# A change to a kernel

A Trainium2 kernel in raw Bass. Each change is traced through the code before it is run; then its result is given, and at the end why.

## The inputs

From the reference program:

~~~python
kernel_name = 'mk_vit_tower_d1_tok_img768_r4_e5d518'
~~~

The reference program's inputs, by name, type and shape:

~~~text
x: float32 [16, 2, 128, 128]
L0_tok_proj_w: float32 [192, 512]
L0_tok_proj_b: float32 [192]
L0_tok_pos_emb: float32 [1, 64, 192]
L0_attn_in_proj_w: float32 [768, 192]
L0_attn_conv_w: float32 [384, 1, 4]
L0_attn_conv_b: float32 [384]
L0_attn_x_proj_w: float32 [80, 384]
L0_attn_dt_proj_w: float32 [384, 48]
L0_attn_dt_proj_b: float32 [384]
L0_attn_A_log: float32 [384, 16]
L0_attn_D: float32 [384]
L0_attn_out_proj_w: float32 [192, 384]
L0_attn_alpha: float32 [384]
L0_attn_feature_gating: float32 [384]
L0_ffn_gate_w: float32 [8, 192]
L0_ffn_w1: float32 [8, 512, 192]
L0_ffn_w2: float32 [8, 192, 512]
L0_ffn_w3: float32 [8, 512, 192]
L0_ffn_ws1: float32 [512, 192]
L0_ffn_ws2: float32 [192, 512]
L0_ffn_ws3: float32 [512, 192]
~~~

## The kernel

This version passes the check below. Parts that the changes do not touch are left out, as marked.

~~~python
import numpy as np
import concourse.bass as bass
import concourse.mybir as mybir
from concourse.alu_op_type import AluOpType as ALU
from contextlib import ExitStack
F32 = mybir.dt.float32
F32R = mybir.dt.float32r
I32 = mybir.dt.int32
U32 = mybir.dt.uint32
ACT = mybir.ActivationFunctionType
AX = mybir.AxisListType
B, C_IN, IMG, PATCH = 16, 2, 128, 16
S = (IMG // PATCH) ** 2
D = 192
DA, DB = 128, D - 128
PD = C_IN * PATCH * PATCH
PK = PD // 128
T = B * S
TT = T // 128
G = 2
GT = T // G
GB = B // G
TPG = TT // G
I = 384
IC = I // 128
N = 16
# ... lines 27 to 29 left out
NB = N // NQ
PAIRS = TPG // 2
SLICES = NB * PAIRS
UNIT = 2 * NQ * 128
# ... lines 34 to 39 stand in the diff
HC = HID // 128
SLOT_TILES = (2 * T + E * 127) // 128
TILES = TT + SLOT_TILES
ROW = 2 * DA + 4
FIRST_EXPERT, WEIGHT, TOKEN = 2 * DA, 2 * DA + 1, 2 * DA + 3
# ... lines 45 to 47 left out
def program(nc, xT_d, projT_d, projb_d, pos_d, inT_d, par_d, xpT_d, dtT_d, outT_d, gateT_d, w13T_d, w2T_d, out_d):
    ctx = ExitStack()
    with ctx:
        def sb(name, shape, dt=F32):
            return ctx.enter_context(nc.sbuf_tensor(name, shape, dt))
        def sem(name):
            return ctx.enter_context(nc.semaphore(name))
        c_d = nc.dram_tensor("c_scratch", [G, NB, TPG, NQ, 128], F32).ap()
        rows_d = nc.dram_tensor("rows_scratch", [SLOT_TILES * 128, ROW], F32).ap()
        front_at = -(-nc.sbuf_base // 32) * 32
        sb("front_memory", [128, 3584])
        at = [front_at]
        def place(name, shape, dt=F32):
            size = -(-4 * int(np.prod(shape[1:])) // 32) * 32
            t = nc.alloc_sbuf_tensor_at(name, shape, dt, offset=at[0])
            at[0] += size
            return t
# ... lines 65 to 68 left out
        dtT = place("dtT", [R, I])
        posb = place("posb", [128, D])
# ... lines 71 to 77 stand in the diff
        sb("late_memory", [128, LATE])
        at[0] = late_at
        steps_and_inputs = place("dt_uT", [128, G, 2, IC, GT])
# ... lines 81 to 90 left out
        at[0] = late_at
        w13 = place("w13", [128, E + 1, 3, 2 * HID], F32R)
        assert at[0] == w13_end
        w13_raw = []
        for e in range(E + 1):
            at[0] = late_at + 4 * W13 * e + 4 * 2 * HID
# ... lines 97 to 103 stand in the diff
        te = place("te", [128, SLOT_TILES], I32)
        info = place("info", [128, SLOT_TILES, ROW - 2 * DA])
# ... lines 106 to 113 left out
        outT = sb("outT", [128, IC, D])
# ... lines 115 to 117 left out
        ones = sb("ones", [128, 128])
        before = sb("before", [128, 128])
        iota_i = sb("iota_i", [128, SLOT_TILES], I32)
# ... lines 121 to 126 stand in the diff
        mv = sb("mv", [128, TT, 2])
        veps = sb("veps", [128, TT])
        rstd = sb("rstd", [128, TT])
        xnT = sb("xnT", [128, 2, T])
# ... lines 131 to 138 stand in the diff
        ixf = place("ixf", [128, 2, TT])
        hot = place("hot", [128, 2, TT, E])
        mcum = place("mcum", [128, E, TT + 1])
# ... lines 142 to 153 left out
        sg = sb("sg", [128, G, IC, GT])
        msum = sb("msum", [128, E, TT + 1])
        same_expert = sb("same_expert", [128, E, TT + 1])
        token_i = sb("token_i", [128, TT + 1], I32)
        at[0] = sg_at
# ... lines 159 to 166 left out
        ps = ctx.enter_context(nc.psum_tensor("ps", [128, 8, 512], F32))
# ... lines 168 to 173 left out
        ld_w2s = sem("ld_w2s")
        raw_ld = [sem(f"raw_ld{v}") for v in range(2 * (E + 1))]
        high_ok = sem("high_ok")
        low_ok = sem("low_ok")
# ... lines 178 to 181 left out
        consts_ok = sem("consts_ok")
        patch_mm = sem("patch_mm")
        h0_ok = sem("h0_ok")
        aggr_ok = sem("aggr_ok")
        rstd_ok = sem("rstd_ok")
        xn_ok = sem("xn_ok")
        ends_ok = sem("ends_ok")
        xn_tr = sem("xn_tr")
        xnT_ok = sem("xnT_ok")
        in_mm = sem("in_mm")
        pads_ok = sem("pads_ok")
        hidden_ok = sem("hidden_ok")
# ... lines 194 to 217 left out
        dbu_mm = sem("dbu_mm")
        scan_ok = sem("scan_ok")
        cs_ok = sem("cs_ok")
        nsum_mm = sem("nsum_mm")
        yT_ok = sem("yT_ok")
        ysum_mm = sem("ysum_mm")
        y_ok = sem("y_ok")
        op_mm = sem("op_mm")
        h1_ok = sem("h1_ok")
        zero_ok = sem("zero_ok")
# ... lines 228 to 233 stand in the diff
        rank_mm = sem("rank_mm")
# ... lines 235 to 239 left out
        x_high_ok = sem("x_high_ok")
        x_low_ok = sem("x_low_ok")
        up_a = sem("up_a")
        up_c = sem("up_c")
        sa_ok = sem("sa_ok")
        hm_ok = sem("hm_ok")
# ... lines 246 to 252 left out
        token_ok = sem("token_ok")
# ... lines 254 to 261 stand in the diff
        def of_unit(n):
            return n // (IC * SLICES), n // SLICES % IC, n % SLICES
# ... lines 264 to 267 left out
        def yT(z):
# ... lines 269 to 317 stand in the diff
                    step(j * 2 + s, s % 2, False)
            for s in range(TILES - 2, TILES + 1):
                step(s, s % 2, True)
        @block.sync
        def _(sp):
            xT_v = xT_d.rearrange("(k p) t -> p k t", p=128)
            for t in range(TPG):
                sp.dma_start(xT[:, :, 128 * t:128 * (t + 1)], xT_v[:, :, 128 * t:128 * (t + 1)]).then_inc(ld_x[t], 16)
            sp.dma_start(xT[:, :, GT:T], xT_v[:, :, GT:T]).then_inc(ld_x[TPG], 16)
            def load_half(v):
                e, half = HALVES[v]
                if half == 0:
                    sp.dma_start(w13_raw[e][:, 0, :], w13T_d[e, 0:DA, :]).then_inc(raw_ld[v], 16)
                else:
                    for rows in (slice(0, DB), slice(DB, 128)):
                        sp.dma_start(w13_raw[e][rows, 1, :], w13T_d[e, DA:D, :]).then_inc(raw_ld[v], 16)
# ... lines 334 to 354 left out
            def load_w2(e):
                sp.dma_start(w2[:, e, :].rearrange("p (c d) -> p c d", c=HC),
                             w2T_d[e].rearrange("(c p) d -> p c d", p=128)).then_inc(ld_w2 if e else ld_w2s, 16)
            LAST = UNITS - SLICES
            sp.wait_ge(dbu_mm, IC * SLICES)
            sp.wait_ge(u_ok, G * IC)
            for v in range(IN_SCAN):
                load_half(v)
# ... lines 363 to 394 stand in the diff
            def store_shared(n):
                sp.wait_ge(ysb_ok, n + 1)
                sp.dma_start(sum_v[n], ysb[:, n % 2, :]).then_inc(y_st[n % 2], 16)
# ... lines 398 to 400 left out
            sp.wait_ge(scat_st, 16 * 2 * TT)
# ... lines 402 to 413 left out
            sp.wait_ge(sum_st, 16 * SLOT_TILES)
# ... lines 415 to 420 stand in the diff
            g, i, s = of_unit(n)
            pool.wait_ge(scan_ok, n + 1)
            if i == 0 and s % PAIRS == 0:
                pool.wait_ge(c_ld[s // PAIRS], 16 * (g + 1))
            pool.tensor_tensor(states[:, n % SLOTS, :], states[:, n % SLOTS, :], c_all[:, s, :],
                               ALU.mult).then_inc(cs_ok, 1)
        def inputs_of(eng, g, i):
            eng.wait_ge(dt_ok, IC * g + i + 1)
            end = dt[:, g, i, S - 1::S]
# ... lines 430 to 433 left out
        def _(pool):
            link = [0]
            def chain(ins):
                link[0] += 1
                ins.then_inc(pool_c, 1)
                pool.wait_ge(pool_c, link[0])
# ... lines 440 to 463 left out
            for n in range(UNITS):
# ... lines 465 to 467 left out
                if n in (36, 38):
                    pool.wait_ge(cs_ok, n + 1)
                    low_part(pool, (n - 36) // 2)
                    pool.wait_ge(low_ok, (n - 34) // 2)
# ... lines 472 to 484 stand in the diff
                    pool.indirect_dma_start(
                        out=rows_d, out_offset=bass.IndirectOffsetOnAxis(ap=pos_i[:, k, t:t + 1], axis=0),
                        in_=xn[:, t, :], in_offset=None).then_inc(scat_st, 16)
            def add_result(n, s, r):
                pool.tensor_copy(token_r[:, r:r + 1], token[:, n]).then_inc(token_ok, 1)
                pool.wait_ge(ysb_ok, s + 1)
                wait(pool, sum_st, s * 16 + 16 * -TT)
# ... lines 492 to 502 left out
                    add_result(bass.ds(j * 2 + n, 1), j * 2 + (n + TT), n % 2)
# ... lines 504 to 512 stand in the diff
        def _(act):
            link = [0]
            def chain(ins):
                link[0] += 1
                ins.then_inc(act_c, 1)
                act.wait_ge(act_c, link[0])
# ... lines 519 to 531 left out
            for z in range(0, SLOT_TILES, 4):
                end = min(z + 4, SLOT_TILES)
# ... lines 534 to 590 left out
            def y_transposed(z):
                act.wait_ge(nsum_mm, SLICES * (z + 1))
                if z >= 2:
                    act.wait_ge(ysum_mm, z - 1)
                act.activation(yT(z), summed_banks(z), ACT.Copy).then_inc(yT_ok, 1)
# ... lines 596 to 624 left out
            for k in range(4, G * IC * NB):
# ... lines 626 to 646 left out
                if k == 18:
                    act.wait_ge(dbu_mm, IC * SLICES)
                    for v in range(IN_SCAN):
                        high_part(act, v)
                if k == 18:
                    act.wait_ge(hidden_ok, 4 * IC)
                    act.activation(sg[:, 1, :, :], sg[:, 1, :, :], ACT.Silu).then_inc(hidden_ok, 1)
# ... lines 654 to 665 stand in the diff
                act.activation(xs_high[:, r, :, :], source, ACT.Copy).then_inc(x_high_ok, 1)
            def silu(s, r):
                act.wait_ge(up_a, s + 1)
                wait(act, hm_ok, s - 1)
                act.activation(sa[:, r, :], ps[:, r, :], ACT.Silu).then_inc(sa_ok, 1)
            def h_copy(s, r):
                act.wait_ge(hm_tr, s + 1)
# ... lines 673 to 688 stand in the diff
            link = [0]
            def chain(ins):
                link[0] += 1
                ins.then_inc(dve_c, 1)
                dve.wait_ge(dve_c, link[0])
# ... lines 694 to 696 left out
            def moments(g, added):
                tiles = range(TPG * g, TPG * (g + 1))
# ... lines 699 to 703 left out
            def summed_rows(g, add, added, last_norm=None):
                tiles = range(TPG * g, TPG * (g + 1))
                for t in tiles:
                    add(t)
                    if t > tiles[0]:
                        statistics(t - 1, added)
                    if last_norm and t == tiles[last_norm[1]]:
                        normed(last_norm[0])
                moments(g, added)
            def normed(n):
                dve.wait_ge(rstd_ok, n + 1)
                for t in range(TPG * (n % G), TPG * (n % G) + TPG):
                    dve.tensor_scalar(xn[:, t, 0:D], h0[:, t, :], mv[:, t, 0:1], rstd[:, t:t + 1],
                                      ALU.subtract, ALU.mult).then_inc(xn_ok, 1)
                if n >= G:
                    dve.wait_ge(xn_ok, TPG * (n + 1))
                    tiles = slice(TPG * (n % G), TPG * (n % G) + TPG)
                    dve.tensor_copy(xn[:, tiles, D:2 * DA], xn[:, tiles, DA:D]).then_inc(ends_ok, 1)
# ... lines 722 to 777 left out
            def scanned(n):
# ... lines 779 to 782 left out
                dve.tensor_tensor_scan(
                    states[:, n % SLOTS, :], decays[:, n // PAIRS % DBUF, n % PAIRS, :, :, :].rearrange("p q n s -> p (q n s)"),
                    unit_banks(n).rearrange("p b n -> p (b n)"), 0.0, ALU.mult, ALU.add).then_inc(scan_ok, 1)
            def gated_sum(z):
                g, i = z // IC, z % IC
                dve.wait_ge(ysum_mm, z + 1)
                dve.wait_ge(gate_ok, g + 1)
                dve.tensor_tensor(sg[:, g, i, :], ps[:, YBANK, :], sg[:, g, i, :], ALU.mult).then_inc(y_ok, 1)
# ... lines 791 to 796 stand in the diff
                if n in (2, 4):
# ... lines 798 to 800 left out
                if n == 8:
# ... lines 802 to 808 stand in the diff
                if n in (35, 37, 39):
# ... lines 810 to 838 stand in the diff
                    hot[:, :, :, :].rearrange("p k t e -> p (k t) e"),
                    iota[:, 0:E].unsqueeze(1).to_broadcast([128, 2 * TT, E]),
                    ixf[:, :, :].rearrange("p k t -> p (k t)").unsqueeze(2).to_broadcast([128, 2 * TT, E]),
                    ALU.is_equal))
                chain(dve.tensor_tensor(msum[:, :, 1:].rearrange("p e t -> p t e"), hot[:, 0, :, :], hot[:, 1, :, :],
                                        ALU.add))
                dve.tensor_tensor_scan(mcum[:, :, :].rearrange("p e t -> p (e t)"),
                                       same_expert[:, :, :].rearrange("p e t -> p (e t)"),
# ... lines 847 to 860 stand in the diff
                dve.tensor_copy(rank[:, :, :], ranks[:, :, 0:TT].rearrange("p e t -> p t e"))
                chain(dve.tensor_copy(cnt[:, :], ranks[:, :, TT]))
                gt_v = gt[:, :].rearrange("p (e k) -> p e k", k=TT)
                chain(dve.tensor_tensor(gt_v, cnt[:, :].unsqueeze(2).to_broadcast([128, E, TT]),
                                        steps[:, :].unsqueeze(1).to_broadcast([128, E, TT]), ALU.is_gt))
                chain(dve.tensor_reduce(ntile[:, :], gt_v, AX.X, ALU.add))
                chain(dve.tensor_tensor_scan(tend[:, :], ones[:, 0:E], ntile[:, :], 0.0, ALU.mult, ALU.add))
                chain(dve.tensor_tensor(base[:, :], tend[:, :], ntile[:, :], ALU.subtract))
            def slots():
                chain(dve.tensor_scalar(base[:, :], base[:, :], 128.0, None, ALU.mult))
                chain(dve.tensor_tensor(rank[:, :, :], rank[:, :, :],
                                        base[:, :].unsqueeze(1).to_broadcast([128, TT, E]), ALU.add))
                for k in range(2):
                    last = dve.tensor_tensor(hot[:, k, :, :], hot[:, k, :, :], rank[:, :, :], ALU.mult)
                chain(last)
                chain(dve.tensor_reduce(posf[:, :, :], hot[:, :, :, :], AX.X, ALU.add))
                dve.tensor_copy(pos_i[:, :, :], posf[:, :, :]).then_inc(pos_ok, 1)
            def tile_experts():
                chain(dve.tensor_tensor(tcmp[:, :, :], iota[:, :].unsqueeze(2).to_broadcast([128, SLOT_TILES, E]),
                                        tend[:, :].unsqueeze(1).to_broadcast([128, SLOT_TILES, E]), ALU.is_ge))
                chain(dve.tensor_reduce(tef[:, :], tcmp[:, :, :], AX.X, ALU.add))
                chain(dve.tensor_scalar(tef[:, :], tef[:, :], float(E - 1), None, ALU.min))
                dve.tensor_copy(te[:, :], tef[:, :]).then_inc(te_ok, 1)
            def slot_weights():
# ... lines 885 to 893 left out
                dve.tensor_tensor(weight[:, :], chosen[:, 0, :], chosen[:, 1, :], ALU.add).then_inc(slots_ok, 1)
                dve.wait_ge(slots_ok, 1)
                for r in range(2):
                    dve.wait_ge(y_st[r], 16 * TT // 2)
# ... lines 898 to 904 stand in the diff
                                  ALU.subtract).then_inc(x_low_ok, 1)
            def gated(s, r):
                dve.wait_ge(up_c, s + 1)
                dve.wait_ge(sa_ok, s + 1)
                dve.tensor_tensor(hm[:, r, :], ps[:, 2 + r, :], sa[:, r, :], ALU.mult).then_inc(hm_ok, 1)
            def result(s, r):
                dve.wait_ge(down_mm, s + 1)
                if isinstance(s, int) and s < TT:
                    wait(dve, y_st[r], 16 * (s // 2))
                    dve.tensor_tensor(ysb[:, r, :], ps[:, 6 + r, 0:D], h0[:, s, :], ALU.add).then_inc(ysb_ok, 1)
                    return
                if not isinstance(s, int) or s >= TT + 2:
                    dve.wait_ge(sum_st, s * 16 + -16 * (TT + 1))
                n = slice(s - TT, s - TT + 1) if isinstance(s, int) else bass.ds(s + -TT, 1)
# ... lines 919 to 931 stand in the diff
            def transposes(n):
                g = n % G
# ... lines 934 to 940 stand in the diff
                    pe.wait_ge(xn_ok, TPG * n + q + 1)
                    pe.transpose(ps[:, banks[0], 128 * q:128 * (q + 1)], xn[:, TPG * g + q, 0:DA], ident[:, :])
                if n >= G:
                    pe.wait_ge(ends_ok, n - G + 1)
                for q in range(TPG):
                    last = pe.transpose(ps[0:end, banks[1], 128 * q:128 * (q + 1)], xn[:, TPG * g + q, DA:DA + end],
                                        ident[:, :])
                last.then_inc(xn_tr, 1)
# ... lines 949 to 1048 left out
            def summed(n):
                z, s = n // SLICES, n % SLICES
                pe.wait_ge(cs_ok, n + 1)
                if s == 0:
                    if z >= 2:
                        pe.wait_ge(yT_ok, z - 1)
                    else:
                        pe.wait_ge(uT_ok, 1) if z == 0 else pe.wait_ge(hidden_ok, 2 * IC + 1)
                for q in range(2):
                    t = 2 * (s % PAIRS) + q
                    for c in range(NQ):
                        at_state = (q * NQ + c) * 128
                        last = pe.matmul(summed_banks(z)[:, 128 * t:128 * (t + 1)],
                                         states[:, n % SLOTS, at_state:at_state + 128], ident[:, :],
# ... lines 1063 to 1091 stand in the diff
                if n in (34, 36, 38, 40):
                    output((n - 34) // 2)
# ... lines 1094 to 1105 left out
                if n in (26, 28, 30):
                    if n == 26:
# ... lines 1108 to 1121 stand in the diff
            def x_transposes(s, r):
                if isinstance(s, int) and s < TT:
                    return
                pe.wait_ge(xs_ld[r], s * 8 + (16 - 8 * r - 8 * TT))
                pe.wait_ge(x_low_ok, s)
                pe.transpose(ps[:, 4, 0:128], xs[:, r, 0:DA], ident[:, :])
                pe.transpose(ps[:, 4, 128:256], xs[:, r, DA:], ident[:, :]).then_inc(xs_tr, 1)
            def expert(weights, s):
                if isinstance(s, int) and s < TT:
# ... lines 1131 to 1150 stand in the diff
                for c in range(HC):
                    last = pe.transpose(ps[:, 5, 128 * c:128 * (c + 1)], hm[:, r, 128 * c:128 * (c + 1)], ident[:, :])
                last.then_inc(hm_tr, 1)
# ... lines 1154 to 1161 stand in the diff
                for c in range(HC):
# ... lines 1163 to 1193 stand in the diff
           L0_attn_x_proj_w, L0_attn_dt_proj_w, L0_attn_dt_proj_b, L0_attn_A_log, L0_attn_D, L0_attn_out_proj_w,
# ... lines 1195 to 1229 left out
~~~

## The check

Each version is built for the chip and then run in the instruction-level simulator with its race detector on. The run must end, and the outputs must be finite and agree with the reference within bounds. A version can fail by a data race, a semaphore race, a deadlock, NaN or inf, wrong values, a read of memory that it has not written, or a refusal by the build. The simulator fills memory that was never written with NaN and refuses most reads of bytes that still belong to an earlier tile.

## Change 1, to the kernel above

~~~diff
--- before.py
+++ after.py
@@ -34,6 +34,7 @@
 UNITS = G * IC * SLICES
 ROW_B, ROW_C, XP = 64, 96, 112
 SLOTS, DBUF = 4, 3
+STAGED = 3
 POOL_SLICES = 5
 E = 8
 HID = 512
@@ -71,7 +72,9 @@
         projb = place("projb", [128, D])
         assert at[0] <= front_at + 4 * 3584
         at[0] = front_at
-        ends_high = place("ends_high", [128, 2, 2 * HID], F32R)
+        ends_high = place("ends_high", [128, STAGED, 2 * HID], F32R)
+        xs_high = place("xs_high", [128, 2, 2, 128], F32R)
+        assert at[0] <= front_at + 4 * 3584
         W13 = 3 * 2 * HID
         LATE = 37376
         late_at = -(-nc.sbuf_base // 32) * 32
@@ -97,7 +100,6 @@
             w13_raw.append(place(f"w13_raw{e}", [128, 2, 2 * HID]))
         w2 = place("w2", [128, E + 1, HC * D])
         xs = place("xs", [128, 2, 2 * DA])
-        xs_high = place("xs_high", [128, 2, 2, 128], F32R)
         xs_low = place("xs_low", [128, 2, 2, 128], F32R)
         ysb = place("ysb", [128, 2, D])
         tef = place("tef", [128, SLOT_TILES])
@@ -121,6 +123,7 @@
         iota = sb("iota", [128, SLOT_TILES])
         steps = sb("steps", [128, TT])
         neghalf = sb("neghalf", [128, TPG])
+        negmean = sb("negmean", [128, TPG])
         h0 = sb("h0", [128, TT, D])
         xn = sb("xn", [128, TT, ROW])
         stats = sb("stats", [128, TT, 6])
@@ -131,8 +134,8 @@
         ssm_at = -(-nc.sbuf_base // 32) * 32
         ssm = sb("ssm", [XP, G, GT])
         at[0] = ssm_at
-        lg = place("lg", [128, TT, E])
-        sc = place("sc", [128, TT, E])
+        lg = place("lg", [128, TT, E + 2])
+        sc = place("sc", [128, TT, E + 2])
         red = place("red", [128, 4, TT])
         m8 = place("m8", [128, TT, 8])
         ix = place("ix", [128, TT, 8], U32)
@@ -228,6 +231,8 @@
         zero_st = sem("zero_st")
         ids_ok = sem("ids_ok")
         lg_mm = sem("lg_mm")
+        lg_ok = sem("lg_ok")
+        top_ok = sem("top_ok")
         lmax_ok = sem("lmax_ok")
         lexp_ok = sem("lexp_ok")
         mcum_ok = sem("mcum_ok")
@@ -254,8 +259,10 @@
         add_start = sem("add_start")
         spare_st = sem("spare_st")
         sum_st = sem("sum_st")
+        def pair_bank(p):
+            return ps[:, 2 * p + 1, 0:2 * D].rearrange("p (q d) -> p q d", q=2)
         def with_output_bank(t):
-            return ps[:, YBANK if t > TPG and t % 2 else FBANK, 0:D]
+            return ps[:, FBANK, 0:D] if t < TPG else pair_bank((t - TPG) // 2)[:, t % 2, :]
         ORDER = [(0, 0), (0, 1), (0, 2), (1, 0), (1, 1), (1, 2), (0, 3), (0, 4), (0, 5), (1, 3), (1, 4), (1, 5)]
         PROJ_BANK = [4, 5, 6, 7, 4, 5, 5, 6, 7, 7, 7, 7]
         YBANK, FBANK = 6, 7
@@ -269,49 +276,53 @@
             return xnT[:, z % 2, GT * (z // IC):GT * (z // IC + 1)]
         rows_v = rows_d.rearrange("(s p) d -> s p d", p=128)
         sum_v = out_d.rearrange("(s p) d -> s p d", p=128)
-        HALVES = [(0, 0), (0, 1), (1, 0), (2, 0), (2, 1), (3, 0), (3, 1), (1, 1)] + [
-            (e, half) for e in range(4, E + 1) for half in range(2)]
-        IN_SCAN, BY_POOL = 2, 10
+        HALVES = [(0, 0), (0, 1), (8, 0), (1, 0), (2, 0), (2, 1), (3, 0), (3, 1), (4, 1), (1, 1), (4, 0), (5, 0),
+                  (5, 1), (6, 0), (6, 1), (7, 0), (7, 1), (8, 1)]
+        IN_SCAN, BY_POOL = 2, 5
         ENDS = [v for v in range(len(HALVES)) if HALVES[v][1]]
         def converted_at(s):
-            first = IN_SCAN + 2 * (s + 1)
-            return range(first, min(first + 2, len(HALVES))) if s >= -1 else range(0)
+            first = CONVERTED + 2 * (s - FIRST_STEP)
+            return range(first, min(first + 2, len(HALVES)))
         def low_at(s):
-            first = BY_POOL + 2 * (s - 3)
-            return range(first, min(first + 2, len(HALVES))) if s >= 3 else range(0)
+            first = BY_POOL + 1 + 2 * (s - FIRST_STEP)
+            return range(first, min(first + 2, len(HALVES)))
         def high_part(act, v):
             e, half = HALVES[v]
             act.wait_ge(raw_ld[v], 16 * (1 + half))
             if half == 0:
                 act.activation(w13[:, e, 0, :], w13_raw[e][:, 0, :], ACT.Copy).then_inc(high_ok, 1)
                 return
-            slot = ENDS.index(v) % 2
-            if ENDS.index(v) >= 2:
-                act.wait_ge(low_ok, ENDS[ENDS.index(v) - 2] + 1)
+            slot = ENDS.index(v) % STAGED
+            if ENDS.index(v) >= STAGED:
+                act.wait_ge(low_ok, ENDS[ENDS.index(v) - STAGED] + 1)
             act.activation(ends_high[DB:, slot, :], w13_raw[e][DB:, 1, :], ACT.Copy)
             act.activation(w13[0:DB, e, 2, :], w13_raw[e][0:DB, 1, :], ACT.Copy).then_inc(high_ok, 1)
         def low_part(eng, v):
             e, half = HALVES[v]
             eng.wait_ge(high_ok, v + 1)
             wait(eng, low_ok, v)
-            rows, high = (slice(DB, 128), ends_high[DB:, ENDS.index(v) % 2, :].bitcast(F32)) if half else (
+            rows, high = (slice(DB, 128), ends_high[DB:, ENDS.index(v) % STAGED, :].bitcast(F32)) if half else (
                 slice(0, 128), w13[:, e, 0, :].bitcast(F32))
             eng.tensor_tensor(w13[rows, e, 1 + half, :], w13_raw[e][rows, half, :], high,
                               ALU.subtract).then_inc(low_ok, 1)
         def wait(eng, signal, count):
             if not isinstance(count, int) or count > 0:
                 eng.wait_ge(signal, count)
+        def early_x(s):
+            if s < 2:
+                return ps[:, 4:8:3, 128 * s:128 * (s + 1)]
+            return xnT[:, :, 128 * s:128 * (s + 1)]
         block = ctx.enter_context(nc.Block())
+        FIRST_STEP, CONVERTED = 2, 10
         LOOP_START = TT + 5
         assert (TILES - 2 - LOOP_START) % 2 == 0
-        def stage_loop(eng, parts, between=None):
+        def stage_loop(eng, parts, between):
             def step(s, r, ends):
                 for lag, part in parts:
                     if not ends or 0 <= s + lag < TILES:
                         part(s + lag, (r + lag) % 2)
-            for s in range(-2, LOOP_START):
-                if between:
-                    between(s)
+            for s in range(FIRST_STEP, LOOP_START):
+                between(s)
                 step(s, s % 2, True)
             with eng.Fori(0, (TILES - 2 - LOOP_START) // 2) as j:
                 for s in range(LOOP_START, LOOP_START + 2):
@@ -363,32 +374,41 @@
             sp.wait_ge(ysum_mm, IC)
             for e in range(2):
                 load_w2(e)
+            sp.wait_ge(ysum_mm, IC + 1)
+            load_half(2)
             sp.wait_ge(decay_ok, G * IC * NB)
             sp.wait_ge(dbu_mm, LAST)
-            load_half(2)
+            load_half(3)
             sp.wait_ge(cs_ok, LAST + 1)
             load_w2(2)
-            for v in (3, 4):
-                sp.wait_ge(dbu_mm, LAST + v - 1)
+            for v in (4, 5):
+                sp.wait_ge(dbu_mm, LAST + v - 2)
                 load_half(v)
             sp.wait_ge(cs_ok, LAST + 3)
             load_w2(3)
             load_w2(4)
-            for v in (5, 6):
-                sp.wait_ge(dbu_mm, LAST + v)
+            sp.wait_ge(dbu_mm, LAST + 5)
+            load_half(6)
+            sp.wait_ge(dbu_mm, LAST + 6)
+            load_half(7)
+            sp.wait_ge(scan_ok, UNITS - 4)
+            load_half(8)
+            sp.wait_ge(dbu_mm, UNITS)
+            sp.wait_ge(scan_ok, UNITS - 2)
+            for v in range(9, 13):
                 load_half(v)
+            sp.wait_ge(scan_ok, UNITS)
+            load_half(13)
+            sp.wait_ge(nsum_mm, UNITS - 3)
+            load_half(14)
+            sp.wait_ge(nsum_mm, UNITS)
+            for v in (15, 16):
+                load_half(v)
+            sp.wait_ge(ysum_mm, G * IC)
+            load_half(17)
             sp.wait_ge(cs_ok, UNITS - 2)
             for e in range(5, E + 1):
                 load_w2(e)
-            sp.wait_ge(cs_ok, UNITS)
-            for v in range(7, 12):
-                load_half(v)
-            sp.wait_ge(nsum_mm, UNITS)
-            for v in range(12, 16):
-                load_half(v)
-            sp.wait_ge(ysum_mm, G * IC)
-            for v in range(16, len(HALVES)):
-                load_half(v)
             def load_rows(n, r):
                 wait(sp, xs_tr, n - 1)
                 sp.dma_start(xs[:, r, :], rows_v[n][:, 0:2 * DA]).then_inc(xs_ld[r], 16)
@@ -415,6 +435,8 @@
         def inverse_deviation(pool, chain, n):
             pool.wait_ge(aggr_ok, n + 1)
             sl = slice(TPG * (n % G), TPG * (n % G) + TPG)
+            if n == G:
+                pool.tensor_scalar(negmean[:, :], mv[:, sl, 0], -1.0, None, ALU.mult)
             chain(pool.tensor_scalar(veps[:, sl], mv[:, sl, 1], EPS, 1.0, ALU.add, ALU.mult))
             pool.tensor_tensor(rstd[:, sl], veps[:, sl], neghalf[:, :], ALU.pow).then_inc(rstd_ok, 1)
         def weighted(pool, n):
@@ -472,13 +494,10 @@
                 if n == 42:
                     inverse_deviation(pool, chain, G)
             pool.wait_ge(cs_ok, UNITS)
-            for v in range(IN_SCAN, IN_SCAN + 3):
-                low_part(pool, v)
-            pool.wait_ge(low_ok, IN_SCAN + 3)
-            inverse_deviation(pool, chain, G + 1)
-            for v in range(IN_SCAN + 3, BY_POOL):
+            for v in range(IN_SCAN, BY_POOL):
                 low_part(pool, v)
             pool.wait_ge(low_ok, BY_POOL)
+            inverse_deviation(pool, chain, G + 1)
             pool.wait_ge(pos_ok, 1)
             for t in range(TT):
                 for k in range(2):
@@ -504,9 +523,10 @@
         def transposed_to_sbuf(act, n):
             g = n % G
             act.wait_ge(xn_tr, n + 1)
-            banks, end = ((2, 3), DB) if n < G else ((FBANK, 4), 128)
+            banks, end = ((2, 3), DB) if n < G else ((4, FBANK), 128)
             act.activation(xnT[:, 0, g * GT:(g + 1) * GT], ps[:, banks[0], :], ACT.Copy).then_inc(xnT_ok, 1)
-            act.activation(xnT[0:end, 1, g * GT:(g + 1) * GT], ps[0:end, banks[1], :], ACT.Copy).then_inc(xnT_ok, 1)
+            if n <= G:
+                act.activation(xnT[0:end, 1, g * GT:(g + 1) * GT], ps[0:end, banks[1], :], ACT.Copy).then_inc(xnT_ok, 1)
             if n >= G:
                 act.wait_ge(xnT_ok, 2 * (n + 1))
         @block.scalar
@@ -654,12 +674,22 @@
                     gate_ends(1)
                 if k % NB == NB - 1 and k >= 2 * NB - 1:
                     y_transposed(k // NB - 1)
+            high_part(act, 2)
+            act.wait_ge(rstd_ok, G + 1)
+            for t in range(TPG):
+                last = act.activation(xn[:, t, 0:D], h0[:, t, :], ACT.Identity, bias=negmean[:, t:t + 1])
+            chain(last)
+            for t in range(TPG):
+                last = act.activation(xn[:, t, 0:D], xn[:, t, 0:D], ACT.Copy, scale=rstd[:, t:t + 1]).then_inc(xn_ok, 1)
+            act.wait_ge(xn_ok, TPG * (G + 1))
+            act.activation(xn[:, 0:TPG, D:2 * DA], xn[:, 0:TPG, DA:D], ACT.Copy).then_inc(ends_ok, 1)
+            for v in (3, 4):
+                high_part(act, v)
             transposed_to_sbuf(act, G)
-            act.wait_ge(cs_ok, UNITS - 1)
             def x_high(s, r):
                 wait(act, up_c, s - 1)
                 if isinstance(s, int) and s < TT:
-                    source = xnT[:, :, 128 * s:128 * (s + 1)]
+                    source = early_x(s)
                 else:
                     act.wait_ge(xs_tr, s + (1 - TT))
                     source = ps[:, 4, 0:256].rearrange("p (k n) -> p k n", k=2)
@@ -673,16 +703,29 @@
                 act.activation(hT[:, r, :, :], ps[:, 5, :].rearrange("p (c n) -> p c n", c=HC),
                                ACT.Copy).then_inc(hT_ok, 1)
             def between(s):
-                if s == 0:
-                    act.wait_ge(dbu_mm, UNITS)
-                    y_transposed(G * IC - 1)
-                if s == 1:
-                    transposed_to_sbuf(act, G + 1)
-                if s == 2:
-                    act.wait_ge(lmax_ok, 1)
-                    act.activation(sc[:, :, :], lg[:, :, :], ACT.Exp).then_inc(lexp_ok, 1)
                 for v in converted_at(s):
                     high_part(act, v)
+            x_high(0, 0)
+            x_high(1, 1)
+            act.preload_act_table_set("silu_and_others")
+            for v in (5, 6):
+                high_part(act, v)
+            act.wait_ge(dbu_mm, UNITS)
+            y_transposed(G * IC - 1)
+            high_part(act, 7)
+            silu(0, 0)
+            high_part(act, 8)
+            x_high(2, 0)
+            silu(1, 1)
+            high_part(act, 9)
+            h_copy(0, 0)
+            transposed_to_sbuf(act, G + 1)
+            x_high(3, 1)
+            act.preload_act_table_set("natural_log_exp_and_others")
+            act.wait_ge(lmax_ok, 1)
+            act.activation(sc[:, :, :], lg[:, :, :], ACT.Exp).then_inc(lexp_ok, 1)
+            silu(2, 0)
+            h_copy(1, 1)
             stage_loop(act, [(1, silu), (2, x_high), (0, h_copy)], between)
         @block.vector
         def _(dve):
@@ -791,6 +834,10 @@
             def with_output(t):
                 dve.wait_ge(op_mm, t + 1)
                 dve.tensor_tensor(h0[:, t, :], with_output_bank(t), h0[:, t, :], ALU.add).then_inc(h1_ok, 1)
+            def pair_with_output(p):
+                dve.wait_ge(op_mm, TPG + p + 1)
+                tiles = slice(TPG + 2 * p, TPG + 2 * p + 2)
+                dve.tensor_tensor(h0[:, tiles, :], pair_bank(p), h0[:, tiles, :], ALU.add).then_inc(h1_ok, 1)
             time_step(0, 0)
             for n in range(UNITS):
                 scanned(n)
@@ -802,7 +849,7 @@
                     b_columns(1)
                 if n in (16, 17, 18):
                     time_step(1, n - 16)
-                if n % SLICES == SLICES - 2 and n >= SLICES:
+                if n >= SLICES and n % SLICES == (SLICES // 2 if n > UNITS - SLICES else SLICES - 2):
                     gated_sum(n // SLICES - 1)
                 if n in (34, 36, 38, 40):
                     with_output((n - 34) // 2)
@@ -810,29 +857,36 @@
                     statistics((n - 35) // 2, h1_ok)
                 if n == 41:
                     moments(0, h1_ok)
-                if n == 45:
-                    normed(G)
-            def over_e(ap):
-                return ap.unsqueeze(2).to_broadcast([128, TT, E])
             def second_rows():
-                gated_sum(G * IC - 1)
-                summed_rows(1, with_output, h1_ok)
+                for p in range(2):
+                    pair_with_output(p)
+                for t in range(TPG, TT):
+                    dve.wait_ge(h1_ok, TPG + (t - TPG) // 2 + 1)
+                    last = dve.bn_stats(stats[:, t, :], h0[:, t, :])
+                chain(last)
+                for t in range(TPG, TT):
+                    last = dve.bn_aggr(mv[:, t, :], stats[:, t, :])
+                last.then_inc(aggr_ok, 1)
+            def read_logits(g):
+                dve.wait_ge(lg_mm, g + 1)
+                tiles = slice(TPG * g, TPG * (g + 1))
+                bank = 4 if g else YBANK
+                dve.tensor_copy(lg[:, tiles, 0:E], ps[:, bank, 0:TPG * E].rearrange("p (t e) -> p t e", t=TPG)
+                                ).then_inc(lg_ok, 1)
+            def largest(g):
+                dve.wait_ge(lg_ok, g + 1)
+                for t in range(TPG * g, TPG * (g + 1)):
+                    last = dve.max(m8[:, t, :], lg[:, t, 0:E])
+                last.then_inc(top_ok, 1)
+            def largest_at(g):
+                dve.wait_ge(top_ok, g + 1)
+                for t in range(TPG * g, TPG * (g + 1)):
+                    last = dve.max_index(ix[:, t, :], m8[:, t, :], lg[:, t, 0:E])
+                chain(last)
             def shifted_logits():
-                dve.wait_ge(lg_mm, G)
-                chain(dve.tensor_copy(lg[:, :, :], ps[:, 4, 0:TT * E].rearrange("p (t e) -> p t e", t=TT)))
-                chain(dve.tensor_reduce(red[:, 0, :], lg[:, :, :], AX.X, ALU.max))
-                dve.tensor_tensor(lg[:, :, :], lg[:, :, :], over_e(red[:, 0, :]), ALU.subtract).then_inc(lmax_ok, 1)
-            def top_two():
-                dve.wait_ge(lexp_ok, 1)
-                chain(dve.tensor_reduce(red[:, 1, :], sc[:, :, :], AX.X, ALU.add))
-                chain(dve.reciprocal(red[:, 1, :], red[:, 1, :]))
-                chain(dve.tensor_tensor(sc[:, :, :], sc[:, :, :], over_e(red[:, 1, :]), ALU.mult))
-                for t in range(TT):
-                    last = dve.max(m8[:, t, :], sc[:, t, :])
-                chain(last)
-                for t in range(TT):
-                    last = dve.max_index(ix[:, t, :], m8[:, t, :], sc[:, t, :])
-                chain(last)
+                chain(dve.tensor_copy(lg[:, :, E:E + 2], m8[:, :, 0:2]))
+                dve.tensor_tensor(lg[:, :, :], lg[:, :, :], m8[:, :, 0:1].to_broadcast([128, TT, E + 2]),
+                                  ALU.subtract).then_inc(lmax_ok, 1)
             def one_hots():
                 chain(dve.tensor_copy(ixf[:, :, :], ix[:, :, 0:2].rearrange("p t k -> p k t")))
                 chain(dve.tensor_tensor(
@@ -847,14 +901,18 @@
                                        msum[:, :, :].rearrange("p e t -> p (e t)"), 0.0,
                                        ALU.mult, ALU.add).then_inc(mcum_ok, 1)
             def token_weights():
-                chain(dve.tensor_tensor(red[:, 2, :], m8[:, :, 0], m8[:, :, 1], ALU.add))
+                dve.wait_ge(lexp_ok, 1)
+                chain(dve.tensor_reduce(red[:, 1, :], sc[:, :, 0:E], AX.X, ALU.add))
+                chain(dve.reciprocal(red[:, 1, :], red[:, 1, :]))
+                chain(dve.tensor_tensor(sc[:, :, E:E + 2], sc[:, :, E:E + 2],
+                                        red[:, 1, :].unsqueeze(2).to_broadcast([128, TT, 2]), ALU.mult))
+                chain(dve.tensor_tensor(red[:, 2, :], sc[:, :, E], sc[:, :, E + 1], ALU.add))
                 chain(dve.tensor_scalar(red[:, 2, :], red[:, 2, :], 1e-20, None, ALU.add))
                 chain(dve.reciprocal(red[:, 2, :], red[:, 2, :]))
                 dve.wait_ge(ids_ok, 1)
                 dve.tensor_copy(xn[:, :, FIRST_EXPERT], ixf[:, 0, :])
-                for k in range(2):
-                    last = dve.tensor_tensor(xn[:, :, WEIGHT + k], m8[:, :, k], red[:, 2, :], ALU.mult)
-                chain(last)
+                chain(dve.tensor_tensor(xn[:, :, WEIGHT:WEIGHT + 2], sc[:, :, E:E + 2],
+                                        red[:, 2, :].unsqueeze(2).to_broadcast([128, TT, 2]), ALU.mult))
             def tile_counts():
                 dve.wait_ge(rank_mm, 1)
                 ranks = ps[:, 4, 0:E * (TT + 1)].rearrange("p (e t) -> p e t", e=E)
@@ -898,7 +956,7 @@
             def x_low(s, r):
                 dve.wait_ge(x_high_ok, s + 1)
                 if isinstance(s, int) and s < TT:
-                    source = xnT[:, :, 128 * s:128 * (s + 1)]
+                    source = early_x(s)
                 else:
                     source = ps[:, 4, 0:256].rearrange("p (k n) -> p k n", k=2)
                 dve.tensor_tensor(xs_low[:, r, :, :], source, xs_high[:, r, :, :].bitcast(F32),
@@ -919,13 +977,39 @@
                 dve.tensor_tensor(ysb[:, r, :], ps[:, 6 + r, 0:D], weight[:, n].to_broadcast([128, D]),
                                   ALU.mult).then_inc(ysb_ok, 1)
             def between(s):
-                for stage in {0: (second_rows,), 2: (shifted_logits, top_two), 3: (one_hots, token_weights),
-                              4: (tile_counts, slots), 5: (tile_experts,), TT + 1: (slot_weights,)}.get(s, ()):
-                    stage()
-                if s == 1:
-                    normed(G + 1)
+                if s == FIRST_STEP + 1:
+                    tile_experts()
+                if s == TT + 1:
+                    slot_weights()
                 for v in low_at(s):
                     low_part(dve, v)
+            read_logits(0)
+            dve.wait_ge(cs_ok, UNITS - 1)
+            x_low(0, 0)
+            x_low(1, 1)
+            largest(0)
+            largest_at(0)
+            gated_sum(G * IC - 1)
+            second_rows()
+            gated(0, 0)
+            x_low(2, 0)
+            normed(G + 1)
+            dve.wait_ge(xn_tr, G + 2)
+            dve.tensor_copy(xnT[:, 1, GT:T], ps[:, FBANK, :]).then_inc(xnT_ok, 1)
+            gated(1, 1)
+            low_part(dve, BY_POOL)
+            read_logits(1)
+            largest(1)
+            dve.wait_ge(top_ok, G)
+            largest_at(1)
+            shifted_logits()
+            one_hots()
+            token_weights()
+            tile_counts()
+            slots()
+            x_low(3, 1)
+            result(0, 0)
+            gated(2, 0)
             stage_loop(dve, [(1, gated), (2, x_low), (-1, result)], between)
         @block.tensor
         def _(pe):
@@ -934,7 +1018,7 @@
                 if n < G:
                     banks, end = (2, 3), DB
                 else:
-                    banks, end = (FBANK, 4), 128
+                    banks, end = (4, FBANK), 128
                 if n == 1:
                     pe.wait_ge(xnT_ok, 2)
                 for q in range(TPG):
@@ -1063,29 +1147,41 @@
                                          start=(s == 0 and q == 0 and c == 0), stop=True, is_transpose=True,
                                          skip_group_check=True)
                 last.then_inc(nsum_mm, 1)
-            def skip_and_sum(z):
+            def skip(z):
                 g, i = z // IC, z % IC
                 if z:
                     pe.wait_ge(y_ok, z)
                 else:
                     pe.wait_ge(hidden_ok, 2 * IC + 2)
+                if z == G * IC - 1:
+                    pe.wait_ge(lg_ok, 1)
                 pe.matmul(ps[:, YBANK, :], diagD[:, i, :], hid[g][:, i, :], start=True, stop=True)
+            def sum_after_skip(z):
                 pe.wait_ge(yT_ok, z + 1)
                 for q in range(TPG):
                     last = pe.matmul(ps[:, YBANK, 128 * q:128 * (q + 1)], yT(z)[:, 128 * q:128 * (q + 1)], ident[:, :],
                                      start=False, stop=True, is_transpose=True, skip_group_check=True)
                 last.then_inc(ysum_mm, 1)
             def output(t):
-                g, q = t // TPG, t % TPG
-                if q == 0:
-                    pe.wait_ge(y_ok, IC * (g + 1))
-                    pe.wait_ge(xnT_ok, 2 * (G + 1)) if g else pe.wait_ge(hidden_ok, 4 * IC)
-                if g == 0 and t or g and q >= 2:
-                    pe.wait_ge(h1_ok, t - g)
+                if t == 0:
+                    pe.wait_ge(y_ok, IC)
+                    pe.wait_ge(hidden_ok, 4 * IC)
+                else:
+                    pe.wait_ge(h1_ok, t)
                 for i in range(IC):
-                    last = pe.matmul(with_output_bank(t), sg[:, g, i, 128 * q:128 * (q + 1)], outT[:, i, :],
+                    last = pe.matmul(with_output_bank(t), sg[:, 0, i, 128 * t:128 * (t + 1)], outT[:, i, :],
                                      start=(i == 0), stop=(i == IC - 1))
                 last.then_inc(op_mm, 1)
+            def pair_output(p, chunks):
+                pe.wait_ge(y_ok, IC + chunks[-1] + 1)
+                pe.wait_ge(scan_ok, UNITS - 1 + p)
+                for q in range(2):
+                    t = 2 * p + q
+                    for i in chunks:
+                        last = pe.matmul(with_output_bank(TPG + t), sg[:, 1, i, 128 * t:128 * (t + 1)], outT[:, i, :],
+                                         start=(i == 0), stop=True, skip_group_check=True)
+                if chunks[-1] == IC - 1:
+                    last.then_inc(op_mm, 1)
             LAG = SLOTS - 1
             for n in range(UNITS):
                 inputs(n)
@@ -1108,14 +1204,14 @@
                         pe.wait_ge(uT_ok, IC * G)
                     project(3 * IC + (n - 26) // 2)
                 if n >= SLICES + LAG and n % SLICES == LAG + 1:
-                    skip_and_sum(n // SLICES - 1)
-            transposes(G)
-            for n in range(UNITS - LAG, UNITS - 1):
-                summed(n)
+                    skip(n // SLICES - 1)
+                    sum_after_skip(n // SLICES - 1)
             def logits(g):
-                pe.wait_ge(xnT_ok, 2 * (G + G))
+                pe.wait_ge(xnT_ok, 2 * (G + g + 1))
+                if g == 0:
+                    pe.wait_ge(y_ok, G * IC - 1)
                 for t in range(TPG * g, TPG * (g + 1)):
-                    o = ps[:, 4, t * E:(t + 1) * E]
+                    o = ps[:, 4 if g else YBANK, (t - TPG * g) * E:(t - TPG * g + 1) * E]
                     pe.matmul(o, xnT[:, 0, 128 * t:128 * (t + 1)], gateTa[:, :], start=True, stop=False)
                     last = pe.matmul(o, xnT[0:DB, 1, 128 * t:128 * (t + 1)], gateTb[:, :], start=False, stop=True)
                 last.then_inc(lg_mm, 1)
@@ -1131,20 +1227,26 @@
                     return weights[:, 0]
                 n = slice(s - TT, s - TT + 1) if isinstance(s, int) else bass.ds(s + -TT, 1)
                 return weights[:, 1:E + 1][:, pe.value_load(te[0:1, n], min_val=0, max_val=E - 1)]
+            def up_half(s, r, we, c):
+                high, low = xs_high[:, r, :, :], xs_low[:, r, :, :]
+                o = ps[:, 2 * c + r, :]
+                wh, wl, ends = (we[:, k, c * HID:(c + 1) * HID] for k in range(3))
+                pe.matmul(o, high[:, 0, :], wh, start=True, stop=False)
+                pe.matmul(o, high[:, 0, :], wl, start=False, stop=False)
+                pe.matmul(o, low[:, 0, :], wh, start=False, stop=False)
+                pe.matmul(o, low[:, 0, :], wl, start=False, stop=False)
+                pe.matmul(o, high[:, 1, :], ends, start=False, stop=False)
+                return pe.matmul(o, low[:, 1, :], ends, start=False, stop=True)
+            def up_first(s, r, we):
+                pe.wait_ge(x_low_ok, s + 1)
+                wait(pe, hm_ok, s - 1)
+                up_half(s, r, we, 0).then_inc(up_a, 1)
+            def up_second(s, r, we):
+                up_half(s, r, we, 1).then_inc(up_c, 1)
             def up(s, r):
                 we = expert(w13, s)
-                pe.wait_ge(x_low_ok, s + 1)
-                wait(pe, hm_ok, s - 1)
-                high, low = xs_high[:, r, :, :], xs_low[:, r, :, :]
-                for c, done in ((0, up_a), (1, up_c)):
-                    o = ps[:, 2 * c + r, :]
-                    wh, wl, ends = (we[:, k, c * HID:(c + 1) * HID] for k in range(3))
-                    pe.matmul(o, high[:, 0, :], wh, start=True, stop=False)
-                    pe.matmul(o, high[:, 0, :], wl, start=False, stop=False)
-                    pe.matmul(o, low[:, 0, :], wh, start=False, stop=False)
-                    pe.matmul(o, low[:, 0, :], wl, start=False, stop=False)
-                    pe.matmul(o, high[:, 1, :], ends, start=False, stop=False)
-                    pe.matmul(o, low[:, 1, :], ends, start=False, stop=True).then_inc(done, 1)
+                up_first(s, r, we)
+                up_second(s, r, we)
             def h_transposes(s, r):
                 pe.wait_ge(hm_ok, s + 1)
                 wait(pe, hT_ok, s)
@@ -1154,8 +1256,6 @@
             def down(s, r):
                 we = expert(w2, s)
                 pe.wait_ge(hT_ok, s + 1)
-                if isinstance(s, int) and s == 0:
-                    pe.wait_ge(h1_ok, TT)
                 if isinstance(s, int) and s == 1:
                     pe.wait_ge(xnT_ok, 2 * (G + 2))
                 wait(pe, ysb_ok, s - 1)
@@ -1163,31 +1263,44 @@
                     last = pe.matmul(ps[:, 6 + r, 0:D], hT[:, r, c, :], we[:, c * D:(c + 1) * D],
                                      start=(c == 0), stop=(c == HC - 1))
                 last.then_inc(down_mm, 1)
+            def ranks():
+                pe.wait_ge(mcum_ok, 1)
+                pe.wait_ge(consts_ok, 3)
+                o = ps[:, 4, 0:E * (TT + 1)]
+                pe.matmul(o, ones[:, :], mcum[:, :, :].rearrange("p e t -> p (e t)"), start=True, stop=True)
+                pe.matmul(o.rearrange("p (e t) -> p e t", e=E)[:, :, 0:TT], before[:, :], msum[:, :, 1:],
+                          start=False, stop=True, skip_group_check=True).then_inc(rank_mm, 1)
             def between(s):
-                if s == -1:
-                    pe.wait_ge(ld_w2s, 16)
-                    pe.wait_ge(low_ok, 2)
-                if s == 0:
-                    summed(UNITS - 1)
-                    skip_and_sum(G * IC - 1)
-                    for t in range(TPG, TT):
-                        output(t)
-                if s == 1:
-                    transposes(G + 1)
-                if s == 2:
-                    logits(0)
-                    logits(1)
-                if s == 4:
-                    pe.wait_ge(mcum_ok, 1)
-                    pe.wait_ge(consts_ok, 3)
-                    o = ps[:, 4, 0:E * (TT + 1)]
-                    pe.matmul(o, ones[:, :], mcum[:, :, :].rearrange("p e t -> p (e t)"), start=True, stop=True)
-                    pe.matmul(o.rearrange("p (e t) -> p e t", e=E)[:, :, 0:TT], before[:, :], msum[:, :, 1:],
-                              start=False, stop=True, skip_group_check=True).then_inc(rank_mm, 1)
                 if s == TT - 1:
                     pe.wait_ge(te_ok, 1)
                     pe.wait_ge(ld_w2, 16 * E)
                     pe.wait_ge(low_ok, len(HALVES))
+            shared = w13[:, 0]
+            transposes(G)
+            summed(UNITS - 3)
+            logits(0)
+            pair_output(0, range(IC - 1))
+            summed(UNITS - 2)
+            pair_output(1, range(IC - 1))
+            skip(G * IC - 1)
+            summed(UNITS - 1)
+            sum_after_skip(G * IC - 1)
+            pe.wait_ge(ld_w2s, 16)
+            pe.wait_ge(low_ok, IN_SCAN)
+            up_first(0, 0, shared)
+            for p in range(2):
+                pair_output(p, range(IC - 1, IC))
+            up_second(0, 0, shared)
+            pe.wait_ge(h1_ok, TPG + 2)
+            up(1, 1)
+            h_transposes(0, 0)
+            transposes(G + 1)
+            down(0, 0)
+            logits(1)
+            up_first(2, 0, shared)
+            h_transposes(1, 1)
+            ranks()
+            up_second(2, 0, shared)
             stage_loop(pe, [(1, up), (2, x_transposes), (0, h_transposes), (-1, down)], between)
 _ARRAYS = ("xT", "projT", "projb", "pos", "inT", "params", "xpT", "dtT", "outT", "gateT", "w13T", "w2T")
 def kernel(x, L0_tok_proj_w, L0_tok_proj_b, L0_tok_pos_emb, L0_attn_in_proj_w, L0_attn_conv_w, L0_attn_conv_b,
~~~

### Trace

1. The hunks in order.
- Constants and front memory: `STAGED = 3`, `ends_high` goes to 3 slots, `xs_high` moves to the front block.
- Router buffers: `negmean` is new; `lg` and `sc` grow to `E + 2` columns.
- Semaphores: `lg_ok` and `top_ok`.
- `pair_bank(p)` puts two output tiles side by side in bank 1 (p=0) or bank 3 (p=1).
- `HALVES` order, `converted_at`, `low_at`, `early_x` and `FIRST_STEP`.
- sp: the `load_half` waits.
- pool: `negmean`, and fewer low parts.
- act: `transposed_to_sbuf` banks (4, 7), the norm of group G, and an unrolled prologue.
- dve: `pair_with_output`, top-two on logits, and an unrolled prologue.
- pe: `skip`/`sum_after_skip`, `pair_output`, `up_half`, `ranks`, and an unrolled prologue.

2. Sizes. T=1024, TT=8, TPG=4, IC=3. The loop tests up to 45 and `SLICES` fit UNITS=48, SLICES=8, LAG=3. Front memory holds 3·1024 + 2·2·128 = 3584 words, so the new assert holds exactly. `lg` and `sc` gain 16 words each inside the 1024-word `ssm` area. The lines placing the rest are left out, but the growth is small.

3. Weight halves. `HALVES` has 18 entries covering (0..8)×(0,1) once each. `ENDS` = 1,5,7,8,9,12,14,16,17. Act converts 0,1 in the scan, then 2 to 9 by hand, then 10,11 at s=2 up to 16,17 at s=5. Low parts: pool 0,1 in the scan and 2,3,4 after it; dve 5 by hand, then 6,7 at s=2 up to 16,17 at s=7. Each v occurs once and in order.

4. Staging slots. v=8 reuses slot 0 of v=1 and waits `low_ok` ≥ 2. v=9 reuses slot 1 of v=5 and waits 6; v=12 waits 8; v=14 waits 9. Can v=9 deadlock? Dve issues `low_part(dve, BY_POOL)` after `gated(1, 1)`, which needs `silu(1, 1)`, issued before `high_part(act, 9)`. It also needs `xn_tr` 4, from pe `transposes(G + 1)`, which follows `h_transposes(0, 0)` and needs no `h_copy`. No cycle.

5. Raw loads. The placement lines of the late memory are left out. The waits are consistent with one layout: `(4,1)` waits `scan_ok` 44, `(5,*)` waits 46, `(6,0)` waits 48, `(6,1)` waits `nsum_mm` 45 and `(7,*)` 48. These follow decay slots and state slots in ascending order. No printed line contradicts them.

6. Norm of group G on act. It waits `rstd_ok` 3. Pool writes `negmean` ahead of the chained `veps` and of `rstd`, which carries the increment. The first pass is followed by `chain(last)`, so the in-place scale reads landed data. `xn_ok` goes 8 to 12 by act, then to 16 by dve. Dve passed `lg_mm` 1, which follows `xnT_ok` 6 and so act's increments. The shared semaphore closes there.

7. `xnT_ok` for G+1: act adds one for bank 4, dve one for bank 7. Every reader waits 8 or comes behind act's wait for 8, so their order does not matter. Overwriting banks 4 and 7 by `transposes(G + 1)` comes after `up(1, 1)`, which waited `x_low_ok` 2, and each x_low follows its x_high.

8. Bank 4/7 reads. Act issues `x_high(0, 0)` and `x_high(1, 1)` back to back, while `x_low(0, 0)` on dve waits only `x_high_ok` 1. Can dve read banks 4 and 7 while act still reads them for tile 1? No printed wait forbids it. The Trainium skill's PSUM page counts reads by two engines in one bank and quadrant as a collision. Dve first waits for logits(0), its copy and `cs_ok` 47, so overlap in time is unlikely; this stays a possible fault.

9. Bank 6. `logits(0)` waits `y_ok` 5, so gated_sum(4) has read YBANK. `skip(5)` waits `lg_ok` 1, so the logits are out. `down(0, 0)` follows the last `pair_output`, which waited `y_ok` 6. Closed.

10. Banks 1 and 3. If units alternate over two bank pairs, `scan_ok` 47 frees bank 1 and 48 frees bank 3; `unit_banks` is not printed. `up(1, 1)` writes them after `h1_ok` 6, that is after both pair reads.

11. Contents of bank 1. First call `pair_output(0, range(IC - 1))`, chunks 0,1, with `start=(i == 0)`:
- q=0, i=0: start, columns 0–191 written, bits set.
- q=0, i=1: adds.
- q=1, i=0: `start=True` again, columns 192–383, the same bank on the same partitions.
- q=1, i=1: adds.

Does the second start touch tile q=0? By the Trainium skill's PSUM page, a first matmul clears the written-bits of the whole 2 KiB bank on its quadrants, leaving data in place. So after the call the data of columns 0–191 stands but its bits are clear; columns 192–383 have bits set.

12. Second call `pair_output(0, range(IC - 1, IC))`, i=2 only, `start=False`. For q=0 the bits are clear, so chunk 2 overwrites the sum of chunks 0 and 1. For q=1 the bits are set and it adds. Does anything set bits 0–191 of bank 1 in between? The instructions between are summed(46), pair_output(1) in bank 3, skip(5) and its sum in bank 6, summed(47) and `up_first(0, 0)` in bank 0. None does. `skip_group_check=True` silences only the group check. Bank 3 repeats the pattern for tile 6. The question follows through to a failure.

13. Effect. `pair_with_output` adds to `h0` for tiles 4 and 6 only the third input chunk of the output projection; two thirds of the 384-term sum is lost for 256 tokens. The values are finite. `h0` feeds the norm, the router and the final `result` residual, so the error reaches `out_d` directly and may change experts too.

14. Remaining prologue. PE logits(1) needs `xnT_ok` 8 and `down(0, 0)` needs `h_copy(0, 0)`; both are before act's `lmax_ok` wait. `ranks` follows `mcum_ok`, which comes after dve has read bank 4. `shifted_logits` feeds `Exp`, and `token_weights` waits `lexp_ok`; exp of the top values over the sum gives the old probabilities. `gated(2, 0)` needs `up_second(2, 0)`, after ranks, and `silu(2, 0)`. No hang found.

15. Weighing. The cleared bits of banks 1 and 3 are certain on every schedule and give wrong finite values. The read-against-read overlap of step 8 is only possible. The forecast is that the run ends and the outputs disagree with the reference.

Verdict before the run: it gives wrong values (chance of passing: 6 in 100).

### Result

The version failed with a data race.

~~~text
PsumBankConflict: PSUM bank conflict (core 0): DVE READ(ps) and the earlier Activation READ(ps) both use PSUM bank 4, partitions 0-31, and nothing orders them: the earlier instruction is Activation instruction #281 and engine DVE is only synchronized with Activation instructions through #280.
Prior Instruction I-957 : ACT Activation out=[dt.float32r@xs_high_57_set+256:[[512, 128], [1, 256]]] in=[dt.float32@ps_set+2176:[[4096, 128], [1536, 2], [1, 128]], 0, 1, 0] func=ActivationFunctionType.Copy  update:S[x_high_ok]++1
Current Instruction I-1525 : DVE TensorTensor wait:S[x_high_ok]>=1 out=[dt.float32r@xs_low_78_set:[[512, 128], [1, 256]]] in=[dt.float32@ps_set+2048:[[4096, 128], [1536, 2], [1, 128]], dt.float32@xs_high_57_set:[[512, 128], [1, 256]]] op=AluOpType.subtract  update:S[x_low_ok]++1
~~~

## Trying a fix

Step 8 found the race: I-1525 is `x_low(0, 0)`, waiting `x_high_ok` 1, which covers Activation through #280; I-957, #281, is `x_high(1, 1)` reading bank 4. Both tiles' high parts must finish first. Steps 11 and 12 found another fault: only q=0, i=0 may start a pair's bank.

~~~diff
--- before.py
+++ after.py
@@ -986,4 +986,5 @@
             read_logits(0)
             dve.wait_ge(cs_ok, UNITS - 1)
+            dve.wait_ge(x_high_ok, 2)
             x_low(0, 0)
             x_low(1, 1)
@@ -1180,5 +1181,5 @@
                     for i in chunks:
                         last = pe.matmul(with_output_bank(TPG + t), sg[:, 1, i, 128 * t:128 * (t + 1)], outT[:, i, :],
-                                         start=(i == 0), stop=True, skip_group_check=True)
+                                         start=(q == 0 and i == 0), stop=True, skip_group_check=True)
                 if chunks[-1] == IC - 1:
                     last.then_inc(op_mm, 1)
~~~

The added wait puts both Activation reads of banks 4 and 7 before either DVE read; `x_high(1, 1)` needs nothing from `x_low`, so no cycle arises. With one start per pair bank, the second tile's first chunk overwrites on clear bits and every last chunk adds. The remaining risk is the late-memory layout, whose placement is partly left out, and any later overlap that the first race hid. Chance of passing: 77 in 100.

The patched version passed the check.

The pass confirms that the added wait orders the pair and that both edits build and agree with the reference; the patched version was not run on a chip. It cures the race and keeps the rest of the change, giving up only the overlap of `x_low(0, 0)` with `x_high(1, 1)`. The start edit was not tested alone, so the pass does not prove that it was needed. The try's "must finish first" is too strict: `x_high(1, 1)` ordered after `x_low(0, 0)` would order the pair as well.

## Why change 1 failed

The Trainium skill's PSUM page decides the case: two engines may not use one bank and quadrant at once, reads against reads included, so some wait must order them. Before the change, early tiles read `xnT` in SBUF, where these two reads, by Act and DVE, need no order. Later tiles read bank 4, but `x_high` waits `xs_tr`, and PE's `x_transposes` first waits for the previous tile's `x_low_ok`.

On a chip the two reads, if they met, would raise `PSUM_COLLISION` and mostly return wrong data. Whether they meet in time was not run.

The trace in hindsight. Step 8 named the exact pair and wrote "No printed wait forbids it", then filed it as "a possible fault" because an overlap in time seemed unlikely. No duration was worked out, and the check asks for an ordering, not for a meeting in time. That was enough to put this first. Step 15 ranked wrong values above it, although a race stops the run before outputs are compared.

The second fault, of steps 11 to 13, follows from the skill's PSUM page, but no run reached it: the first run stopped at the race, and the patched version has `start=(q == 0 and i == 0)`. It also rests on `summed_banks`, which is not printed, keeping clear of bank 1.

To carry over. When a change moves an operand read by both Act and DVE from SBUF to PSUM, check that each engine's read is ordered against every read or write of the same bank and quadrant by another engine, the next tile's included. An unordered pair that the checker rejects outranks a wrong value found only at the end.
